# A change to a kernel

A Trainium2 kernel in raw Bass. Each change is traced through the code before it is run; then its result is given, and at the end why.

## The inputs

The reference program's inputs, by name, type and shape:

~~~text
x: float32 [4, 256, 256]
ctx_512: float32 [4, 256, 64]
L0_attn_Wq: float32 [256, 256]
L0_attn_Wk: float32 [256, 256]
L0_attn_Wv: float32 [256, 256]
L0_attn_Wo: float32 [256, 256]
L0_attn_rms_w: float32 [256]
L0_xattn_W_k: float32 [64, 64]
L0_xattn_b_k: float32 [64]
L0_xattn_ln_gamma: float32 [256]
L0_xattn_ln_beta: float32 [256]
L0_ffn_Wr: float32 [256, 8]
L0_ffn_We: float32 [8, 256, 256]
L0_ffn_be: float32 [8, 256]
~~~

## The kernel

This version passes the check below. Parts that the changes do not touch are left out, as marked.

~~~python
from contextlib import ExitStack
import numpy as np
import concourse.bass as bass
from concourse import mybir
F32 = mybir.dt.float32
F32R = mybir.dt.float32r
U32 = mybir.dt.uint32
ALU = mybir.AluOpType
ACT = mybir.ActivationFunctionType
AX_X = mybir.AxisListType.X
P = 128
B, T, D = 4, 256, 256
TILES = T // P
KC = D // P
H, DH = 16, 16
GROUPS = H * DH // P
PAIRS = 4
QUADS = H // 4
ROT = DH // 4
DC = 64
E, TOP = 8, 2
UNITS = TILES * E // 2
EARLY = 6
LN_EPS, RMS_EPS, SIM_EPS = 1e-5, 1e-5, 1e-6
SIM_SCALE = T ** -0.5
FRONT_STEPS, BACK_STEPS = 2, 16
C_IDENT = 0
C_COS = C_IDENT + P
C_SIN = C_COS + TILES * ROT
C_KDEC = C_SIN + TILES * 2 * ROT
C_QDEC = C_KDEC + H
C_PICK = C_QDEC + GROUPS * P
C_BLOCK = C_PICK + 4
C_IOTA = C_BLOCK + P
C_ALL = C_IOTA + E
def shape_constants():
    f = np.float32
    start = 2.0 ** (-2.0 ** (-(np.log2(H) - 3)))
    slopes = np.array([start * start ** i for i in range(H)], f)
    r = np.exp(-slopes.astype(np.float64))
    pos = np.arange(P)
    c = np.zeros((P, C_ALL), f)
    c[:, C_IDENT:C_IDENT + P] = np.eye(P, dtype=f)
    freq = (f(1.0 / 1024.0) ** np.linspace(0.0, 1.0, ROT, dtype=f)).astype(f)
    theta = (np.arange(T, dtype=f)[:, None] * freq[None, :]).astype(f).astype(np.float64)
    cos = np.cos(theta).reshape(TILES, P, ROT).transpose(1, 0, 2)
    sin = np.sin(theta).reshape(TILES, P, ROT).transpose(1, 0, 2)
    c[:, C_COS:C_SIN] = cos.reshape(P, -1)
    c[:, C_SIN:C_KDEC] = np.stack([sin, -sin], axis=2).reshape(P, -1)
    c[:, C_KDEC:C_QDEC] = r[None, :] ** (P - 1.0 - pos[:, None])
    head_of_row = np.arange(P) // DH
    for g in range(GROUPS):
        c[:, C_QDEC + g * P:C_QDEC + (g + 1) * P] = r[g * 8 + head_of_row][:, None] ** (pos[None, :] + 1.0)
    c[:, C_PICK:C_BLOCK] = (head_of_row[:, None] % 4) == np.arange(4)[None, :]
    c[:, C_BLOCK:C_IOTA] = head_of_row[:, None] == head_of_row[None, :]
    c[:, C_IOTA:] = np.arange(E)[None, :]
    diff = pos[None, :] - pos[:, None]
    decay = np.where(diff[:, None, :] >= 0, r[None, :, None] ** np.maximum(diff, 0)[:, None, :], 0.0)
    return c, decay.astype(f).reshape(P, H * P)
class Count:
    def __init__(self, each):
        self.each, self.n, self.i = each, 0, 0
    def begin(self, i):
        self.i, self.n = i, 0
    def tick(self):
        self.n += 1
        return 1
    def now(self):
        return self.i * self.each + self.n
def decoder_layer(nc, x, ctx, wq, wk, wv, wo, rms_w, w_k, b_k, ln_gamma, ln_beta, wr, we, be,
                  consts, decay, out):
    with ExitStack() as stack:
        def sb(name, shape, dt=F32):
            return stack.enter_context(nc.sbuf_tensor(name, shape, dt))
        def sem(name):
            return stack.enter_context(nc.semaphore(name))
        cst = sb("cst", [P, C_ALL])
        dec = sb("dec", [P, H, P])
        w_qkv = sb("w_qkv", [P, KC, 3 * D])
        w_qkv_s = [sb(f"w_qkv_{n}", [P, KC, 3 * D], F32R) for n in ("hi", "lo")]
        w_o = sb("w_o", [P, KC, D])
# ... lines 82 to 96 left out
        ident = cst[:, C_IDENT:C_IDENT + P]
# ... lines 98 to 109 left out
        qk = sb("qk", [P, TILES, 2 * D])
        rot_a = sb("rot_a", [P, TILES, 2 * H, 2, ROT])
        rot_b = sb("rot_b", [P, TILES, 2 * H, 2, ROT])
        vpad = sb("vpad", [P, TILES, H, 2 * DH])
        qx = sb("qx", [P, TILES, GROUPS, 4, P])
        kT = sb("kT", [P, TILES, GROUPS, P])
        kd = sb("kd", [P, D])
        qd = sb("qd", [P, GROUPS, P])
        state = sb("state", [P, GROUPS, P])
        probs = sb("probs", [P, TILES, H, P])
        attT = sb("attT", [P, TILES, GROUPS, P])
        sqT = sb("sqT", [P, TILES, GROUPS, P])
        rms_ve = sb("rms_ve", [P, TILES])
# ... lines 123 to 150 left out
        biases = sb("biases", [P, TILES, D])
        acc = sb("acc", [P, TILES, D])
        outb = sb("outb", [P, TILES, D])
        bank = [stack.enter_context(nc.psum_tensor(f"bank{n}", [P, 512], F32)) for n in range(6)]
        ebank = [stack.enter_context(nc.psum_tensor(f"ebank{n}", [P, 512], F32)) for n in range(2)]
        def is_last(b):
            return isinstance(b, int) and b == B - 1
        def biases_after(b):
            return 8 if isinstance(b, int) and b >= B - 2 else 12
        def expert_bank(b, u):
            if isinstance(b, int) and b == B - 2 and u >= EARLY:
                return bank[5 if u == 6 else 0]
            return bank[u] if 2 <= u < (EARLY if is_last(b) else 4) else ebank[(u + 1) % 2]
        s_x, s_ctx = sem("x_loaded"), sem("ctx_loaded")
        s_cst, s_dec, s_wo, s_wx, s_bx, s_gb, s_wr, s_be = (
            sem(f"{n}_loaded") for n in ("consts", "decay", "wo", "wctx", "bctx", "gamma_beta", "wr", "be"))
# ... lines 167 to 183 left out
        s_rb, s_rot, s_kd = sem("rotary_cross_terms"), sem("rotated"), sem("k_decayed")
        s_qkT_ps, s_qkT, s_qd = sem("qkT_in_psum"), sem("qkT_on_sbuf"), sem("q_decayed")
        s_st_ps, s_st = sem("state_in_psum"), sem("state_masked")
        s_sc_ps, s_sc = sem("scores_in_psum"), sem("scores_decayed")
        s_at_ps, s_at = sem("attention_in_psum"), sem("attention_on_sbuf")
# ... lines 189 to 195 left out
        s_gate_s = sem("gate_parts_ready")
# ... lines 197 to 199 left out
        s_ex, s_exd = sem("expert_pair_in_psum"), sem("expert_products_added")
        s_st0, s_st1 = sem("tile0_stored"), sem("tile1_stored")
        block = stack.enter_context(nc.Block())
        def passes(eng, body):
            body(0, True, False, False)
            body(1, True, True, False)
            with eng.Fori(2, B) as i:
                body(i, True, True, True)
            body(B, False, True, True)
            body(B + 1, False, False, True)
        @block.sync
        def _(sp):
            def load_x(i):
                sp.dma_start(xin[:], x[i].rearrange("(t p) d -> p t d", p=P)).then_inc(s_x, 16)
            load_x(0)
            for n, w in enumerate((wq, wk, wv)):
                sp.dma_start(w_qkv[:, :, n * D:(n + 1) * D], w.rearrange("(c p) n -> p c n", p=P)).then_inc(s_wqkv[n], 16)
            for t in range(TILES):
                sp.dma_start(b_ctx[t * DC:(t + 1) * DC], b_k.rearrange("(p a) -> p a", a=1)).then_inc(s_bx, 16)
            sp.dma_start(dec[:], decay.rearrange("p (h n) -> p h n", h=H)).then_inc(s_dec, 16)
            sp.dma_start(w_o[:], wo.rearrange("(c p) n -> p c n", p=P)).then_inc(s_wo, 16)
            for c in range(KC):
                sp.dma_start(rms_col[:, c:c + 1], rms_w[c * P:(c + 1) * P].rearrange("(p a) -> p a", a=1)).then_inc(s_wo, 16)
            for c in range(KC):
                sp.dma_start(w_e[:, c].rearrange("p (e f) -> p e f", e=E),
                             we.rearrange("e (c p) f -> p c e f", p=P)[:, c]).then_inc(s_we[c], 16)
            sp.dma_start(gam[:], ln_gamma.partition_broadcast(P)).then_inc(s_gb, 16)
            sp.dma_start(bet[:], ln_beta.partition_broadcast(P)).then_inc(s_gb, 16)
            sp.dma_start(w_r[:], wr.rearrange("(c p) e -> p c e", p=P)).then_inc(s_wr, 16)
            sp.wait_ge(s_const, 5)
            for k in range(3):
                sp.dma_start(b_e[32 * k:32 * k + E], be).then_inc(s_be, 16)
            def body(i, front, back, experts):
                if front and back:
                    sp.wait_ge(s_norm[0], TILES * i)
                    sp.wait_ge(s_xres, i)
                    load_x(i)
                    sp.wait_ge(s_c_ps, 3 * (i - 1) + 1)
                    sp.dma_start(cin[:], ctx[i].rearrange("(t p) d -> p t d", p=P)).then_inc(s_ctx, 16)
                if experts:
                    b = i - 2
                    for t, done in ((0, s_st0), (1, s_st1)):
                        sp.wait_ge(s_exd, TILES * E * (b + 1) - 1 + t)
                        sp.dma_start(out[b].rearrange("(t p) d -> p t d", p=P)[:, t, :], outb[:, t, :]).then_inc(done, 16)
            passes(sp, body)
            sp.wait_ge(s_st0, 16 * B)
            sp.wait_ge(s_st1, 16 * B)
        @block.gpsimd
        def _(pool):
            nc.gpsimd.memset(nhalf[:], -0.5).then_inc(s_const, 1)
            nc.gpsimd.memset(onescol[:], 1.0).then_inc(s_const, 1)
            nc.gpsimd.memset(vpad[:], 0.0).then_inc(s_const, 1)
            nc.gpsimd.memset(b_e[:], 0.0).then_inc(s_const, 1)
            nc.gpsimd.memset(gate_s[:].bitcast(F32), 0.0).then_inc(s_const, 1)
            pool.wait_ge(s_const, 5)
            def rsqrt(dst, src, i, ready, done, each=1):
                pool.wait_ge(ready, each * (i + 1))
                nc.gpsimd.tensor_tensor(dst[:], src[:], nhalf[:], ALU.pow).then_inc(done, 1)
            def body(i, front, back, experts):
                if back:
                    rsqrt(rs[1], ve[1], i - 1, s_var[1], s_rstd[1])
                if front:
                    rsqrt(rs[0], ve[0], i, s_var[0], s_rstd[0])
                if experts:
                    pool.wait_ge(s_gb_sb, i - 1)
                    pool.wait_ge(s_exd, TILES * E * (i - 2) + biases_after(i - 2))
                    nc.gpsimd.tensor_tensor(acc[:], acc[:], biases[:], ALU.add).then_inc(s_acc, 1)
                if back:
                    rsqrt(rs[3], ve[3], i - 1, s_sv, s_sr)
                for t in range(TILES if front else 0):
                    pool.wait_ge(s_qk, TILES * i + t + 1)
                    v = qk[:, t, :].rearrange("p (h a r) -> p h a r", a=2, r=DH // 2)
                    for a in range(2):
                        at = C_SIN + (t * 2 + a) * ROT
                        sin = cst[:, at:at + ROT].unsqueeze(1).to_broadcast([P, 2 * H, ROT])
                        nc.gpsimd.tensor_tensor(rot_b[:, t, :, a, :], v[:, :, 1 - a, 0:ROT], sin,
                                                ALU.mult).then_inc(s_rb, 1)
                if front:
                    pool.wait_ge(s_rot, TILES * i + 1)
                    kdec = cst[:, C_KDEC:C_KDEC + H].unsqueeze(2).to_broadcast([P, H, DH])
                    nc.gpsimd.tensor_tensor(kd[:].rearrange("p (h d) -> p h d", h=H),
                                            qk[:, 0, D:].rearrange("p (h d) -> p h d", h=H), kdec,
                                            ALU.mult).then_inc(s_kd, 1)
                if back:
                    rsqrt(rs[2], ve[2], i - 1, s_var[2], s_rstd[2])
                if front and not back:
                    pool.wait_ge(s_hi, 2)
                    nc.gpsimd.tensor_tensor(w_e_s[1][:, 0], w_e[:, 0], w_e_s[0][:, 0].bitcast(F32),
                                            ALU.subtract).then_inc(s_lo, 1)
                if front:
                    rsqrt(rms_rs, rms_ve, i, s_rms_var, s_rms_rstd, TILES)
            passes(pool, body)
        @block.scalar
        def _(act):
            act.dma_start(cst[:], consts).then_inc(s_cst, 16)
            act.wait_ge(s_const, 1)
            act.activation(act_warm[:], nhalf[:], ACT.Exp)
# ... lines 297 to 300 left out
            def body(i, front, back, experts):
# ... lines 302 to 304 left out
                def high_weights(n):
                    act.wait_ge(s_wqkv[n], 16)
                    act.copy(w_qkv_s[0][:, :, n * D:(n + 1) * D], w_qkv[:, :, n * D:(n + 1) * D]).then_inc(s_wqkv_hi, 1)
                def transposed(n, b, banks, dst):
                    for t in range(TILES):
                        act.wait_ge(s_nT_ps[n], TILES * b + t + 1)
                        act.copy(dst[:, :, t * P:(t + 1) * P],
                                 banks[t][:, 0:D].rearrange("p (c n) -> p c n", c=KC)).then_inc(s_nT[n], 1)
                def queries_keys(t):
                    act.wait_ge(s_qkv_ps, TILES * i + t + 1)
                    act.copy(qk[:, t, :], bank[t][:]).then_inc(s_qk, 1)
                def values(t):
                    vp = vpad[:, t].rearrange("p (k a) n -> p k (a n)", a=2)
                    for a in range(2):
                        o = nc.scalar.copy(vp[:, :, a * 48:a * 48 + DH],
                                           bank[2 + t][:, 0:D].rearrange("p (k a n) -> p k a n", a=2, n=DH)[:, :, a, :])
                    o.then_inc(s_v, 1)
                def normalize_similarities(t):
                    act.activation(z[:, t], sim_banks[t][:, 0:T], ACT.Identity, bias=sim_b[:, t:t + 1],
                                   scale=rs[3][:, t:t + 1]).then_inc(s_z, 1)
                def softmax_exp(t):
                    act.wait_ge(s_nm, TILES * j + t + 1)
                    act.activation(ez[:, t], zb[:, t], ACT.Exp, bias=nmax[:, t:t + 1],
                                   accum_out=esum[:, t:t + 1]).then_inc(s_ez, 1)
                def head_queries(t):
                    act.wait_ge(s_qkT_ps, TILES * i + t + 1)
                    act.copy(kT[:, t], bank[t][:, D:].rearrange("p (g n) -> p g n", g=GROUPS))
                    for k in range(4):
                        o = act.activation(qx[:, t, :, k, :], bank[t][:, 0:D].rearrange("p (g n) -> p g n", g=GROUPS),
                                           ACT.Copy, scale=cst[:, C_PICK + k:C_PICK + k + 1])
                    o.then_inc(s_qkT, 1)
                def attention_out(t):
                    act.wait_ge(s_at_ps, TILES * i + t + 1)
                    src = bank[t][:, 0:D].rearrange("p (g n) -> p g n", g=GROUPS)
                    act.activation(sqT[:, t], src, ACT.Square)
                    act.copy(attT[:, t], src).then_inc(s_at, 1)
                if back:
                    transposed(1, j, bank[4:6], pT)
                if front and not back:
# ... lines 344 to 402 left out
                if back:
# ... lines 404 to 406 left out
                    if experts:
                        act.wait_ge(s_acc, i - 1)
                    act.copy(biases[:], bank[1][:].rearrange("p (t n) -> p t n", t=TILES)).then_inc(s_gb_sb, 1)
            passes(act, body)
        @block.vector
        def _(dve):
            vf, vb = Count(FRONT_STEPS), Count(BACK_STEPS)
            def ln_stats(n, src, ready):
                for t in range(TILES):
                    nc.vector.bn_stats(stats[n][:, t, :], src(t))
                dve.drain()
                for t in range(TILES):
                    nc.vector.bn_aggr(mv[n][:, t, :], stats[n][:, t, :])
                dve.drain()
                nc.vector.tensor_scalar(ve[n][:], mv[n][:, :, 1], SIM_EPS if n == 3 else LN_EPS, None,
                                        ALU.add).then_inc(ready, 1)
            def ln_apply(n, src, b):
                dve.wait_ge(s_rstd[n], b + 1)
                for t in range(TILES):
                    nc.vector.tensor_scalar(norm[n][:, t, :], src[:, t, :], mv[n][:, t, 0:1], rs[n][:, t:t + 1],
                                            ALU.subtract, ALU.mult).then_inc(s_norm[n], 1)
            def low_parts(n, b, banks, dst):
                for t in range(TILES):
                    dve.wait_ge(s_nT[n], TILES * b + t + 1)
                    cols = slice(t * P, (t + 1) * P)
                    nc.vector.tensor_tensor(dst[1][:, :, cols], banks[t][:, 0:D].rearrange("p (c n) -> p c n", c=KC),
                                            dst[0][:, :, cols].bitcast(F32), ALU.subtract).then_inc(s_nT_lo[n], 1)
# ... lines 434 to 452 left out
            def body(i, front, back, experts):
# ... lines 454 to 458 left out
                def low_weights(n):
                    dve.wait_ge(s_wqkv_hi, n + 1)
                    nc.vector.tensor_tensor(w_qkv_s[1][:, :, n * D:(n + 1) * D], w_qkv[:, :, n * D:(n + 1) * D],
                                            w_qkv_s[0][:, :, n * D:(n + 1) * D].bitcast(F32),
                                            ALU.subtract).then_inc(s_wqkv_lo, 1)
# ... lines 464 to 483 left out
                def residual2(t):
                    dve.wait_ge(s_ez, TILES * j + t + 1)
                    nc.vector.reciprocal(rsum[:, t:t + 1], esum[:, t:t + 1]).then_inc(v_back, vb.tick())
                    dve.wait_ge(v_back, vb.now())
                    nc.vector.scalar_tensor_tensor(out=x2[:, t, :], in0=ez[:, t], scalar=rsum[:, t:t + 1],
                                                   in1=x1[:, t, :], op0=ALU.mult, op1=ALU.add).then_inc(s_x2, 1)
                def decay_scores(t):
                    for n in range(QUADS):
                        dve.wait_ge(s_sc_ps, QUADS * (TILES * i + t) + n + 1)
                        nc.vector.tensor_tensor(probs[:, t, 4 * n:4 * n + 4, :],
                                                bank[2 + n][:].rearrange("p (h n) -> p h n", h=4),
                                                dec[:, 4 * n:4 * n + 4, :], ALU.mult).then_inc(s_sc, 1)
                def route():
                    dve.wait_ge(s_lg, i)
                    lgp = ln3_banks[0][:, 0:TILES * 2 * E].rearrange("p (t n e) -> p t e n", n=2, e=E)
                    nc.vector.tensor_reduce(lg[:], lgp, AX_X, ALU.add).then_inc(s_lg_read, 1)
                    dve.drain()
                    for t in range(TILES):
                        nc.vector.max(top[:, t, :], lg[:, t, :]).then_inc(v_back, vb.tick())
                    dve.wait_ge(v_back, vb.now())
                    nc.vector.tensor_tensor(gdiff[:], top[:, :, 1], top[:, :, 0], ALU.subtract).then_inc(s_gd, 1)
                    for t in range(TILES):
                        nc.vector.max_index(idx[:, t, :], top[:, t, :], lg[:, t, :]).then_inc(v_back, vb.tick())
                    dve.wait_ge(v_back, vb.now())
                    nc.vector.tensor_copy(idxf[:], idx[:, :, 0:TOP]).then_inc(v_back, vb.tick())
                    dve.wait_ge(v_back, vb.now())
                    iota = cst[:, C_IOTA:C_IOTA + E].unsqueeze(1).to_broadcast([P, TILES, E])
                    for k in range(TOP):
                        nc.vector.tensor_tensor(onehot[:, k], iota, idxf[:, :, k:k + 1].to_broadcast([P, TILES, E]),
                                                ALU.is_equal)
                    dve.wait_ge(s_ge, i)
                    nc.vector.tensor_scalar(gden[:], gexp[:], 1.0, None, ALU.add).then_inc(v_back, vb.tick())
                    dve.wait_ge(v_back, vb.now())
                    nc.vector.reciprocal(gw[:, 0, :], gden[:]).then_inc(v_back, vb.tick())
                    dve.wait_ge(v_back, vb.now())
                    nc.vector.tensor_tensor(gw[:, 1, :], gexp[:], gw[:, 0, :], ALU.mult).then_inc(v_back, vb.tick())
                    dve.wait_ge(v_back, vb.now())
                    for k in range(TOP):
                        nc.vector.tensor_tensor(gpart[:, k], onehot[:, k],
                                                gw[:, k, :].unsqueeze(2).to_broadcast([P, TILES, E]),
                                                ALU.mult).then_inc(v_back, vb.tick())
                    dve.wait_ge(v_back, vb.now())
                    nc.vector.tensor_tensor(gate[:], gpart[:, 0], gpart[:, 1], ALU.add).then_inc(s_gate, 1)
                    dve.wait_ge(s_gate, i)
                    nc.vector.tensor_copy(gate_s[:, :, 0:E], gate[:]).then_inc(v_back, vb.tick())
                    nc.vector.tensor_copy(gate_s[:, :, 64:64 + E], gate[:]).then_inc(v_back, vb.tick())
                    dve.wait_ge(v_back, vb.now())
                    nc.vector.tensor_tensor(gate_s[:, :, 32:32 + E], gate[:], gate_s[:, :, 0:E].bitcast(F32),
                                            ALU.subtract).then_inc(s_gate_s, 1)
                def late(steady=None, last=None):
                    q = steady if front else last
                    if experts and q is not None:
                        add_units(i - 2, q)
# ... lines 537 to 586 left out
                if front:
                    if not back:
                        dve.wait_ge(s_dec, 16)
                    decay_scores(0)
                    dve.wait_ge(s_qkT, TILES * i + 2)
                    if back:
                        dve.wait_ge(s_at_ps, TILES * i)
                    nc.vector.tensor_tensor(qd[:], bank[1][:, 0:D].rearrange("p (g n) -> p g n", g=GROUPS),
                                            cst[:, C_QDEC:C_QDEC + D].rearrange("p (g n) -> p g n", g=GROUPS),
                                            ALU.mult).then_inc(s_qd, 1)
                if back:
                    low_parts(2, j, ln3_banks, h3T)
                if front:
                    dve.wait_ge(s_st_ps, i + 1)
                    nc.vector.tensor_tensor(state[:], bank[0][:, 0:D].rearrange("p (g n) -> p g n", g=GROUPS),
                                            cst[:, C_BLOCK:C_BLOCK + P].unsqueeze(1).to_broadcast([P, GROUPS, P]),
                                            ALU.mult).then_inc(s_st, 1)
                if front and not back:
                    dve.wait_ge(s_be_hi, 1)
                    nc.vector.tensor_tensor(b_e_s[64:96], b_e[64:96], b_e_s[64:96].bitcast(F32), ALU.subtract).then_inc(s_be_lo, 1)
                    dve.wait_ge(s_hi, 1)
                    nc.vector.tensor_tensor(w_r_s[:, :, 1, :], w_r[:], w_r_s[:, :, 0, :].bitcast(F32), ALU.subtract).then_inc(s_lo, 1)
                if front:
                    decay_scores(1)
                if back:
                    route()
                if front and not back:
                    dve.wait_ge(s_hi, 3)
# ... lines 615 to 621 left out
                if front:
# ... lines 623 to 628 left out
                    for t in range(TILES):
                        dve.wait_ge(s_y, TILES * i + t + 1)
                        nc.vector.scalar_tensor_tensor(out=x1[:, t, :], in0=bank[2 + t][:, 0:D],
                                                       scalar=rms_rs[:, t:t + 1], in1=xres[:, t, :],
                                                       op0=ALU.mult, op1=ALU.add).then_inc(s_x1, 1)
                assert (not front or vf.n == vf.each) and (not back or vb.n == vb.each), (vf.n, vb.n)
            passes(dve, body)
        @block.tensor
        def _(pe):
            pe.wait_ge(s_cst, 16)
            def split_product(dst, a, b, a_cols, b_cols):
                parts = [(0, 0), (1, 0), (0, 1)]
                for n, (ka, kb) in enumerate(parts):
                    for c in range(KC):
                        mm = pe.matmul(dst, a[ka][:, c, a_cols], b[kb][:, c, b_cols],
                                       start=(n == 0 and c == 0), stop=(n == 2 and c == KC - 1))
                return mm
            def keep_clock(n, dst):
                for _ in range(n):
                    pe.matmul(dst[:], ident, cst[:, 0:512], start=True, stop=True)
            def transposes(n, b, banks):
                for t in range(TILES):
                    pe.wait_ge(s_norm[n], TILES * b + t + 1)
                    for c in range(KC):
                        mm = pe.transpose(banks[t][:, c * P:(c + 1) * P], norm[n][:, t, c * P:(c + 1) * P], ident)
                    mm.then_inc(s_nT_ps[n], 1)
            def body(i, front, back, experts):
# ... lines 656 to 659 left out
                def expert_unit(b, u):
                    q, t = divmod(u, TILES)
                    if is_last(b):
                        if u < 2:
                            pe.wait_ge(s_exd, TILES * E * (b - 1) + 8 + 3 + t)
                        elif u == 2:
                            pe.wait_ge(s_lg_read, b + 1)
                        elif u >= EARLY:
                            pe.wait_ge(s_exd, TILES * E * b + 3 + t)
                    elif u == 1:
                        pe.wait_ge(s_lg_read, b + 1)
                    elif u in (2, 3):
                        pe.wait_ge(s_x1, TILES * (b + 1) + t + 1)
                    elif isinstance(b, int) and b == B - 2 and u >= EARLY:
                        pass
                    elif u >= 4:
                        pe.wait_ge(s_exd, TILES * E * b + (0 if u < 6 else 8) + 3 + t)
                    split_product(expert_bank(b, u)[:], h3T, w_e_s, slice(t * P, (t + 1) * P),
                                  slice(2 * q * D, 2 * (q + 1) * D)).then_inc(s_ex, 1)
                def qkv(t):
# ... lines 680 to 686 left out
                    elif back:
                        pe.wait_ge(s_z, TILES * i)
                    split_product(bank[2 + t][:, 0:D], h1T, w_qkv_s, cols, slice(2 * D, 3 * D)).then_inc(s_qkv_ps, 1)
                def scores(t):
                    pe.wait_ge(s_v, TILES * (i + 1))
                    pe.wait_ge(s_qkT, TILES * i + t + 1)
                    for g in range(GROUPS):
                        for half in range(2):
                            n = 2 * g + half
                            if t > 0:
                                pe.wait_ge(s_sc, QUADS * (TILES * i + t - 1) + n + 1)
                            rows = slice(64 * half, 64 * half + 64)
                            pe.matmul(bank[2 + n][:], kT[rows, t, g, :], qx[rows, t, g, :, :],
                                      start=True, stop=True).then_inc(s_sc_ps, 1)
                def state_product():
                    pe.wait_ge(s_kd, i + 1)
                    for g in range(GROUPS):
                        vg = vpad[:, 0].rearrange("p (k a) n -> p k (a n)", a=2)[:, g * PAIRS:(g + 1) * PAIRS]
                        vg = vg.rearrange("p k (u n) -> p k u n", n=DH)[:, :, 0:4:3, :]
                        mm = pe.matmul(bank[0][:, g * P:(g + 1) * P], kd[:, g * P:(g + 1) * P], vg,
                                       start=True, stop=True)
                    mm.then_inc(s_st_ps, 1)
                def attend(t):
                    if t == 0:
                        pe.wait_ge(s_st, i + 1)
                    else:
                        pe.wait_ge(s_qd, i + 1)
                    for g in range(GROUPS):
                        for par in range(2):
                            for q in range(PAIRS):
                                h = g * 8 + q * 2 + par
                                if h % 4 == 0:
                                    pe.wait_ge(s_sc, QUADS * (TILES * i + t) + h // 4 + 1)
                                mm = pe.matmul(bank[t][32 * q:32 * q + 32, g * P:(g + 1) * P], vpad[:, t, h, :],
                                               probs[:, t, h, :],
                                               start=(par == 0), stop=(par == 1 and t == 0))
                        if t == 1:
                            for q in range(PAIRS):
                                mm = pe.matmul(bank[t][32 * q:32 * q + 32, g * P:(g + 1) * P],
                                               state[:, g, 32 * q:32 * q + 32], qd[:, g, :], start=False, stop=True)
                    mm.then_inc(s_at_ps, 1)
                def project(t):
                    pe.wait_ge(s_at, TILES * i + t + 1)
                    for g in range(GROUPS):
                        mm = pe.matmul(bank[4 + t][:, 0:1], sqT[:, t, g, :], onescol[:],
                                       start=(g == 0), stop=(g == GROUPS - 1))
                    mm.then_inc(s_ss, 1)
                    for g in range(GROUPS):
                        mm = pe.matmul(bank[2 + t][:, 0:D], attT[:, t, g, :], w_o[:, g, :],
                                       start=(g == 0), stop=(g == GROUPS - 1))
                    mm.then_inc(s_y, 1)
                def late(steady=(), last=()):
                    for u in (steady if front else last) if experts else ():
                        if back or u >= EARLY:
                            expert_unit(i - 2, u)
# ... lines 742 to 813 left out
                        pe.wait_ge(s_z, TILES * i)
                        keep_clock(1, bank[1])
                if front:
                    state_product()
                    scores(1)
                if back:
                    pe.wait_ge(s_lo, 1 + KC)
                    for t in range(TILES):
                        pe.wait_ge(s_nT_lo[2], TILES * j + t + 1)
                        for n in range(2):
                            for c in range(KC):
                                w = w_r_s[:, c] if n == 0 else w_r_s[:, c, 0]
                                dst = ln3_banks[0][:, t * 2 * E:(t * 2 + 2 - n) * E]
                                mm = pe.matmul(dst, h3T[n][:, c, t * P:(t + 1) * P], w,
                                               start=(n == 0 and c == 0), stop=(n == 1 and c == KC - 1))
                    mm.then_inc(s_lg, 1)
                if front:
                    attend(0)
                    attend(1)
                    pe.wait_ge(s_wo_scaled, KC)
                    project(0)
                elif back:
                    for u in range(3):
                        expert_unit(j, u)
                if back:
                    pe.wait_ge(s_be_lo, 1)
                    if not front:
                        pe.wait_ge(s_exd, TILES * E * j)
                    pe.wait_ge(s_gate_s, i)
                    for t in range(TILES):
                        mm = pe.transpose(bank[0][:, t * P:(t + 1) * P], gate_s[:, t, :].bitcast(F32), ident)
                    mm.then_inc(s_gT_ps, 1)
                if front:
                    project(1)
                elif back:
                    expert_unit(j, 3)
                if back:
                    pe.wait_ge(s_gT, i)
                    for t in range(TILES):
                        mm = pe.matmul(bank[1][:, t * D:(t + 1) * D], gateT[:, t * P:(t + 1) * P], b_e_s[:],
                                       start=True, stop=True)
                    mm.then_inc(s_gb_ps, 1)
                if back and not front:
                    for u in range(4, EARLY):
                        expert_unit(j, u)
            passes(pe, body)
_INS = ["x", "ctx_512", "L0_attn_Wq", "L0_attn_Wk", "L0_attn_Wv", "L0_attn_Wo", "L0_attn_rms_w",
        "L0_xattn_W_k", "L0_xattn_b_k", "L0_xattn_ln_gamma", "L0_xattn_ln_beta",
        "L0_ffn_Wr", "L0_ffn_We", "L0_ffn_be"]
def kernel(**inputs):
# ... lines 864 to 867 left out
    small, decay = shape_constants()
    named = [(name, inputs[name]) for name in _INS] + [("consts", small), ("decay", decay)]
    for name, value in named:
        a = np.ascontiguousarray(value)
        arrays[f"in_{name}"] = a
        args.append(nc.dram_tensor(f"in_{name}", a.shape, mybir.dt.from_np(a.dtype), kind="ExternalInput").ap())
    args.append(nc.dram_tensor("out_0", (B, T, D), F32, kind="ExternalOutput").ap())
# ... lines 875 to 878 left out
~~~

## The check

Each version is built for the chip and then run in the instruction-level simulator with its race detector on. The run must end, and the outputs must be finite and agree with the reference within bounds. A version can fail by a data race, a semaphore race, a deadlock, NaN or inf, wrong values, a read of memory that it has not written, or a refusal by the build. The simulator fills memory that was never written with NaN and refuses most reads of bytes that still belong to an earlier tile.

## Change 1, to the kernel above

~~~diff
--- before.py
+++ after.py
@@ -15,7 +15,9 @@
 H, DH = 16, 16
 GROUPS = H * DH // P
 PAIRS = 4
-QUADS = H // 4
+CH = 64
+HALVES = P // CH
+STATES = 3
 ROT = DH // 4
 DC = 64
 E, TOP = 8, 2
@@ -28,10 +30,10 @@
 C_COS = C_IDENT + P
 C_SIN = C_COS + TILES * ROT
 C_KDEC = C_SIN + TILES * 2 * ROT
-C_QDEC = C_KDEC + H
-C_PICK = C_QDEC + GROUPS * P
-C_BLOCK = C_PICK + 4
-C_IOTA = C_BLOCK + P
+C_QDEC = C_KDEC + STATES * H
+C_PICK = C_QDEC + GROUPS * CH
+C_BLOCK = C_PICK + 2
+C_IOTA = C_BLOCK + 2 * DH
 C_ALL = C_IOTA + E
 def shape_constants():
     f = np.float32
@@ -47,16 +49,19 @@
     sin = np.sin(theta).reshape(TILES, P, ROT).transpose(1, 0, 2)
     c[:, C_COS:C_SIN] = cos.reshape(P, -1)
     c[:, C_SIN:C_KDEC] = np.stack([sin, -sin], axis=2).reshape(P, -1)
-    c[:, C_KDEC:C_QDEC] = r[None, :] ** (P - 1.0 - pos[:, None])
+    for v in range(STATES):
+        c[:, C_KDEC + v * H:C_KDEC + (v + 1) * H] = r[None, :] ** np.maximum(CH * (v + 1) - 1.0 - pos[:, None], 0)
+    c[CH:, C_KDEC:C_KDEC + H] = 0.0
     head_of_row = np.arange(P) // DH
     for g in range(GROUPS):
-        c[:, C_QDEC + g * P:C_QDEC + (g + 1) * P] = r[g * 8 + head_of_row][:, None] ** (pos[None, :] + 1.0)
-    c[:, C_PICK:C_BLOCK] = (head_of_row[:, None] % 4) == np.arange(4)[None, :]
-    c[:, C_BLOCK:C_IOTA] = head_of_row[:, None] == head_of_row[None, :]
+        c[:, C_QDEC + g * CH:C_QDEC + (g + 1) * CH] = r[g * 8 + head_of_row][:, None] ** (pos[None, :CH] + 1.0)
+    c[:, C_PICK:C_BLOCK] = (head_of_row[:, None] % 2) == np.arange(2)[None, :]
+    c[:, C_BLOCK:C_IOTA] = (head_of_row[:, None] % 2) == (np.arange(2 * DH) // DH)[None, :]
     c[:, C_IOTA:] = np.arange(E)[None, :]
-    diff = pos[None, :] - pos[:, None]
-    decay = np.where(diff[:, None, :] >= 0, r[None, :, None] ** np.maximum(diff, 0)[:, None, :], 0.0)
-    return c, decay.astype(f).reshape(P, H * P)
+    diff = (pos[None, :CH] - pos[:, None] % CH)[:, None, :]
+    head = np.arange(GROUPS)[None, :, None] * 8 + np.arange(PAIRS)[:, None, None] * 2 + np.arange(2)[None, None, :]
+    decay = np.where(diff >= 0, r[head.reshape(-1)][None, :, None] ** np.maximum(diff, 0), 0.0)
+    return c, decay.astype(f).reshape(P, H * CH)
 class Count:
     def __init__(self, each):
         self.each, self.n, self.i = each, 0, 0
@@ -75,7 +80,7 @@
         def sem(name):
             return stack.enter_context(nc.semaphore(name))
         cst = sb("cst", [P, C_ALL])
-        dec = sb("dec", [P, H, P])
+        dec = sb("dec", [P, PAIRS, GROUPS * 2 * CH])
         w_qkv = sb("w_qkv", [P, KC, 3 * D])
         w_qkv_s = [sb(f"w_qkv_{n}", [P, KC, 3 * D], F32R) for n in ("hi", "lo")]
         w_o = sb("w_o", [P, KC, D])
@@ -111,12 +116,12 @@
         rot_a = sb("rot_a", [P, TILES, 2 * H, 2, ROT])
         rot_b = sb("rot_b", [P, TILES, 2 * H, 2, ROT])
         vpad = sb("vpad", [P, TILES, H, 2 * DH])
-        qx = sb("qx", [P, TILES, GROUPS, 4, P])
+        qx = sb("qx", [P, TILES, GROUPS, 2, P])
         kT = sb("kT", [P, TILES, GROUPS, P])
-        kd = sb("kd", [P, D])
-        qd = sb("qd", [P, GROUPS, P])
-        state = sb("state", [P, GROUPS, P])
-        probs = sb("probs", [P, TILES, H, P])
+        kd = sb("kd", [P, STATES + 1, D])
+        qd = sb("qd", [P, TILES, GROUPS, P])
+        state = sb("state", [P, STATES * GROUPS, 2 * DH])
+        probs = sb("probs", [P, TILES, PAIRS, GROUPS * 2 * CH])
         attT = sb("attT", [P, TILES, GROUPS, P])
         sqT = sb("sqT", [P, TILES, GROUPS, P])
         rms_ve = sb("rms_ve", [P, TILES])
@@ -151,7 +156,8 @@
         biases = sb("biases", [P, TILES, D])
         acc = sb("acc", [P, TILES, D])
         outb = sb("outb", [P, TILES, D])
-        bank = [stack.enter_context(nc.psum_tensor(f"bank{n}", [P, 512], F32)) for n in range(6)]
+        banks = stack.enter_context(nc.psum_tensor("bank", [P, 6, 512], F32))
+        bank = [banks[:, n, :] for n in range(6)]
         ebank = [stack.enter_context(nc.psum_tensor(f"ebank{n}", [P, 512], F32)) for n in range(2)]
         def is_last(b):
             return isinstance(b, int) and b == B - 1
@@ -200,10 +206,10 @@
         s_ex, s_exd = sem("expert_pair_in_psum"), sem("expert_products_added")
         s_st0, s_st1 = sem("tile0_stored"), sem("tile1_stored")
         block = stack.enter_context(nc.Block())
-        def passes(eng, body):
+        def passes(body):
             body(0, True, False, False)
             body(1, True, True, False)
-            with eng.Fori(2, B) as i:
+            for i in range(2, B):
                 body(i, True, True, True)
             body(B, False, True, True)
             body(B + 1, False, False, True)
@@ -216,7 +222,7 @@
                 sp.dma_start(w_qkv[:, :, n * D:(n + 1) * D], w.rearrange("(c p) n -> p c n", p=P)).then_inc(s_wqkv[n], 16)
             for t in range(TILES):
                 sp.dma_start(b_ctx[t * DC:(t + 1) * DC], b_k.rearrange("(p a) -> p a", a=1)).then_inc(s_bx, 16)
-            sp.dma_start(dec[:], decay.rearrange("p (h n) -> p h n", h=H)).then_inc(s_dec, 16)
+            sp.dma_start(dec[:], decay.rearrange("p (r n) -> p r n", r=PAIRS)).then_inc(s_dec, 16)
             sp.dma_start(w_o[:], wo.rearrange("(c p) n -> p c n", p=P)).then_inc(s_wo, 16)
             for c in range(KC):
                 sp.dma_start(rms_col[:, c:c + 1], rms_w[c * P:(c + 1) * P].rearrange("(p a) -> p a", a=1)).then_inc(s_wo, 16)
@@ -241,7 +247,7 @@
                     for t, done in ((0, s_st0), (1, s_st1)):
                         sp.wait_ge(s_exd, TILES * E * (b + 1) - 1 + t)
                         sp.dma_start(out[b].rearrange("(t p) d -> p t d", p=P)[:, t, :], outb[:, t, :]).then_inc(done, 16)
-            passes(sp, body)
+            passes(body)
             sp.wait_ge(s_st0, 16 * B)
             sp.wait_ge(s_st1, 16 * B)
         @block.gpsimd
@@ -275,10 +281,16 @@
                         nc.gpsimd.tensor_tensor(rot_b[:, t, :, a, :], v[:, :, 1 - a, 0:ROT], sin,
                                                 ALU.mult).then_inc(s_rb, 1)
                 if front:
+                    kdec = cst[:, C_KDEC:C_QDEC].rearrange("p (v h) -> p v h", v=STATES)
                     pool.wait_ge(s_rot, TILES * i + 1)
-                    kdec = cst[:, C_KDEC:C_KDEC + H].unsqueeze(2).to_broadcast([P, H, DH])
-                    nc.gpsimd.tensor_tensor(kd[:].rearrange("p (h d) -> p h d", h=H),
-                                            qk[:, 0, D:].rearrange("p (h d) -> p h d", h=H), kdec,
+                    for v in range(STATES):
+                        nc.gpsimd.tensor_tensor(kd[:, v].rearrange("p (h d) -> p h d", h=H),
+                                                qk[:, 0, D:].rearrange("p (h d) -> p h d", h=H),
+                                                kdec[:, v].unsqueeze(2).to_broadcast([P, H, DH]), ALU.mult)
+                    pool.wait_ge(s_rot, TILES * i + 2)
+                    nc.gpsimd.tensor_tensor(kd[:, STATES].rearrange("p (h d) -> p h d", h=H),
+                                            qk[:, 1, D:].rearrange("p (h d) -> p h d", h=H),
+                                            kdec[:, 0].unsqueeze(2).to_broadcast([P, H, DH]),
                                             ALU.mult).then_inc(s_kd, 1)
                 if back:
                     rsqrt(rs[2], ve[2], i - 1, s_var[2], s_rstd[2])
@@ -288,7 +300,7 @@
                                             ALU.subtract).then_inc(s_lo, 1)
                 if front:
                     rsqrt(rms_rs, rms_ve, i, s_rms_var, s_rms_rstd, TILES)
-            passes(pool, body)
+            passes(body)
         @block.scalar
         def _(act):
             act.dma_start(cst[:], consts).then_inc(s_cst, 16)
@@ -329,15 +341,15 @@
                 def head_queries(t):
                     act.wait_ge(s_qkT_ps, TILES * i + t + 1)
                     act.copy(kT[:, t], bank[t][:, D:].rearrange("p (g n) -> p g n", g=GROUPS))
-                    for k in range(4):
+                    for k in range(2):
                         o = act.activation(qx[:, t, :, k, :], bank[t][:, 0:D].rearrange("p (g n) -> p g n", g=GROUPS),
                                            ACT.Copy, scale=cst[:, C_PICK + k:C_PICK + k + 1])
                     o.then_inc(s_qkT, 1)
                 def attention_out(t):
-                    act.wait_ge(s_at_ps, TILES * i + t + 1)
-                    src = bank[t][:, 0:D].rearrange("p (g n) -> p g n", g=GROUPS)
-                    act.activation(sqT[:, t], src, ACT.Square)
-                    act.copy(attT[:, t], src).then_inc(s_at, 1)
+                    act.wait_ge(s_at_ps, i + 1)
+                    src = banks[:, 0:HALVES, 0:D].rearrange("p c (t g n) -> p t g c n", t=TILES, g=GROUPS)[:, t]
+                    act.activation(sqT[:, t].rearrange("p g (c n) -> p g c n", c=HALVES), src, ACT.Square)
+                    act.copy(attT[:, t].rearrange("p g (c n) -> p g c n", c=HALVES), src).then_inc(s_at, 1)
                 if back:
                     transposed(1, j, bank[4:6], pT)
                 if front and not back:
@@ -407,7 +419,7 @@
                     if experts:
                         act.wait_ge(s_acc, i - 1)
                     act.copy(biases[:], bank[1][:].rearrange("p (t n) -> p t n", t=TILES)).then_inc(s_gb_sb, 1)
-            passes(act, body)
+            passes(body)
         @block.vector
         def _(dve):
             vf, vb = Count(FRONT_STEPS), Count(BACK_STEPS)
@@ -488,11 +500,20 @@
                     nc.vector.scalar_tensor_tensor(out=x2[:, t, :], in0=ez[:, t], scalar=rsum[:, t:t + 1],
                                                    in1=x1[:, t, :], op0=ALU.mult, op1=ALU.add).then_inc(s_x2, 1)
                 def decay_scores(t):
-                    for n in range(QUADS):
-                        dve.wait_ge(s_sc_ps, QUADS * (TILES * i + t) + n + 1)
-                        nc.vector.tensor_tensor(probs[:, t, 4 * n:4 * n + 4, :],
-                                                bank[2 + n][:].rearrange("p (h n) -> p h n", h=4),
-                                                dec[:, 4 * n:4 * n + 4, :], ALU.mult).then_inc(s_sc, 1)
+                    dve.wait_ge(s_sc_ps, TILES * i + t + 1)
+                    for n in range(2):
+                        two = slice(2 * n, 2 * n + 2)
+                        nc.vector.tensor_tensor(probs[:, t, two], banks[:, 2 + 2 * n:4 + 2 * n, 0:GROUPS * 2 * CH],
+                                                dec[:, two], ALU.mult).then_inc(s_sc, 1)
+                def decay_queries(t):
+                    dve.wait_ge(s_qkT, TILES * i + t + 1)
+                    at = CH if t == 0 else 0
+                    qdec = cst[:, C_QDEC:C_PICK].rearrange("p (g n) -> p g n", g=GROUPS)
+                    src = bank[t][:, 0:D].rearrange("p (g n) -> p g n", g=GROUPS)
+                    for h in range(t ^ 1, HALVES):
+                        cols = slice(h * CH, (h + 1) * CH)
+                        o = nc.vector.tensor_tensor(qd[:, t, :, cols], src[:, :, cols], qdec, ALU.mult)
+                    o.then_inc(s_qd, 1)
                 def route():
                     dve.wait_ge(s_lg, i)
                     lgp = ln3_banks[0][:, 0:TILES * 2 * E].rearrange("p (t n e) -> p t e n", n=2, e=E)
@@ -588,19 +609,12 @@
                     if not back:
                         dve.wait_ge(s_dec, 16)
                     decay_scores(0)
-                    dve.wait_ge(s_qkT, TILES * i + 2)
                     if back:
-                        dve.wait_ge(s_at_ps, TILES * i)
-                    nc.vector.tensor_tensor(qd[:], bank[1][:, 0:D].rearrange("p (g n) -> p g n", g=GROUPS),
-                                            cst[:, C_QDEC:C_QDEC + D].rearrange("p (g n) -> p g n", g=GROUPS),
-                                            ALU.mult).then_inc(s_qd, 1)
+                        dve.wait_ge(s_at_ps, i)
+                    decay_queries(0)
+                    decay_queries(1)
                 if back:
                     low_parts(2, j, ln3_banks, h3T)
-                if front:
-                    dve.wait_ge(s_st_ps, i + 1)
-                    nc.vector.tensor_tensor(state[:], bank[0][:, 0:D].rearrange("p (g n) -> p g n", g=GROUPS),
-                                            cst[:, C_BLOCK:C_BLOCK + P].unsqueeze(1).to_broadcast([P, GROUPS, P]),
-                                            ALU.mult).then_inc(s_st, 1)
                 if front and not back:
                     dve.wait_ge(s_be_hi, 1)
                     nc.vector.tensor_tensor(b_e_s[64:96], b_e[64:96], b_e_s[64:96].bitcast(F32), ALU.subtract).then_inc(s_be_lo, 1)
@@ -608,6 +622,10 @@
                     nc.vector.tensor_tensor(w_r_s[:, :, 1, :], w_r[:], w_r_s[:, :, 0, :].bitcast(F32), ALU.subtract).then_inc(s_lo, 1)
                 if front:
                     decay_scores(1)
+                    dve.wait_ge(s_st_ps, i + 1)
+                    block = cst[:, C_BLOCK:C_IOTA].unsqueeze(1).to_broadcast([P, STATES * GROUPS, 2 * DH])
+                    nc.vector.tensor_tensor(state[:], bank[0][:, 0:STATES * GROUPS * 2 * DH].rearrange(
+                        "p (k n) -> p k n", n=2 * DH), block, ALU.mult).then_inc(s_st, 1)
                 if back:
                     route()
                 if front and not back:
@@ -632,7 +650,7 @@
                                                        scalar=rms_rs[:, t:t + 1], in1=xres[:, t, :],
                                                        op0=ALU.mult, op1=ALU.add).then_inc(s_x1, 1)
                 assert (not front or vf.n == vf.each) and (not back or vb.n == vb.each), (vf.n, vb.n)
-            passes(dve, body)
+            passes(body)
         @block.tensor
         def _(pe):
             pe.wait_ge(s_cst, 16)
@@ -644,8 +662,8 @@
                                        start=(n == 0 and c == 0), stop=(n == 2 and c == KC - 1))
                 return mm
             def keep_clock(n, dst):
-                for _ in range(n):
-                    pe.matmul(dst[:], ident, cst[:, 0:512], start=True, stop=True)
+                for _ in range(2 * n):
+                    pe.matmul(dst[:, 0:256], ident, cst[:, 0:256], start=True, stop=True)
             def transposes(n, b, banks):
                 for t in range(TILES):
                     pe.wait_ge(s_norm[n], TILES * b + t + 1)
@@ -690,40 +708,53 @@
                 def scores(t):
                     pe.wait_ge(s_v, TILES * (i + 1))
                     pe.wait_ge(s_qkT, TILES * i + t + 1)
+                    if t > 0:
+                        pe.wait_ge(s_sc, 2 * (TILES * i + t))
                     for g in range(GROUPS):
-                        for half in range(2):
-                            n = 2 * g + half
-                            if t > 0:
-                                pe.wait_ge(s_sc, QUADS * (TILES * i + t - 1) + n + 1)
-                            rows = slice(64 * half, 64 * half + 64)
-                            pe.matmul(bank[2 + n][:], kT[rows, t, g, :], qx[rows, t, g, :, :],
-                                      start=True, stop=True).then_inc(s_sc_ps, 1)
+                        for c in range(HALVES):
+                            half = slice(c * CH, (c + 1) * CH)
+                            for r in range(PAIRS):
+                                rows = slice(32 * r, 32 * r + 32)
+                                mm = pe.matmul(bank[2 + r][half, g * P:(g + 1) * P], kT[rows, t, g, half],
+                                               qx[rows, t, g, :, half], start=True, stop=True)
+                    mm.then_inc(s_sc_ps, 1)
                 def state_product():
                     pe.wait_ge(s_kd, i + 1)
-                    for g in range(GROUPS):
-                        vg = vpad[:, 0].rearrange("p (k a) n -> p k (a n)", a=2)[:, g * PAIRS:(g + 1) * PAIRS]
-                        vg = vg.rearrange("p k (u n) -> p k u n", n=DH)[:, :, 0:4:3, :]
-                        mm = pe.matmul(bank[0][:, g * P:(g + 1) * P], kd[:, g * P:(g + 1) * P], vg,
-                                       start=True, stop=True)
+                    pe.wait_ge(s_qd, TILES * (i + 1))
+                    for t, v, n in ((0, 0, 0), (0, 1, 1), (0, 2, 2), (1, STATES, 2)):
+                        for g in range(GROUPS):
+                            for q in range(PAIRS):
+                                pair = vpad[:, t].rearrange("p (k a) n -> p k (a n)", a=2)[:, g * PAIRS + q]
+                                pair = pair.rearrange("p (u n) -> p u n", n=DH)[:, 0:4:3, :]
+                                at = (n * GROUPS + g) * 2 * DH
+                                first_mm = n < 2 or (v == 2 and g == 0)
+                                mm = pe.matmul(bank[0][32 * q:32 * q + 32, at:at + 2 * DH],
+                                               kd[:, v, g * P + 32 * q:g * P + 32 * q + 32], pair,
+                                               start=first_mm, stop=(n < 2 or (v != 2 and g == GROUPS - 1)))
                     mm.then_inc(s_st_ps, 1)
-                def attend(t):
-                    if t == 0:
-                        pe.wait_ge(s_st, i + 1)
-                    else:
-                        pe.wait_ge(s_qd, i + 1)
-                    for g in range(GROUPS):
-                        for par in range(2):
+                def attend():
+                    pe.wait_ge(s_sc, 2 * TILES * (i + 1))
+                    pe.wait_ge(s_st, i + 1)
+                    for t in range(TILES):
+                        for g in range(GROUPS):
+                            cols = slice((t * GROUPS + g) * CH, (t * GROUPS + g + 1) * CH)
+                            for par in range(2):
+                                at = slice((2 * g + par) * CH, (2 * g + par + 1) * CH)
+                                for c in range(HALVES):
+                                    half = slice(c * CH, (c + 1) * CH)
+                                    for q in range(PAIRS):
+                                        pe.matmul(bank[c][32 * q:32 * q + 32, cols],
+                                                  vpad[half, t, g * 8 + q * 2 + par, :], probs[half, t, q, at],
+                                                  start=(t == 0 and g == 0 and par == 0), stop=False)
+                    for n in range(STATES):
+                        t, c = divmod(n + 1, HALVES)
+                        for g in range(GROUPS):
+                            cols = slice((t * GROUPS + g) * CH, (t * GROUPS + g + 1) * CH)
                             for q in range(PAIRS):
-                                h = g * 8 + q * 2 + par
-                                if h % 4 == 0:
-                                    pe.wait_ge(s_sc, QUADS * (TILES * i + t) + h // 4 + 1)
-                                mm = pe.matmul(bank[t][32 * q:32 * q + 32, g * P:(g + 1) * P], vpad[:, t, h, :],
-                                               probs[:, t, h, :],
-                                               start=(par == 0), stop=(par == 1 and t == 0))
-                        if t == 1:
-                            for q in range(PAIRS):
-                                mm = pe.matmul(bank[t][32 * q:32 * q + 32, g * P:(g + 1) * P],
-                                               state[:, g, 32 * q:32 * q + 32], qd[:, g, :], start=False, stop=True)
+                                rows = slice(32 * q, 32 * q + 32)
+                                mm = pe.matmul(bank[c][rows, cols], state[rows, n * GROUPS + g, :],
+                                               qd[rows, t, g, c * CH:(c + 1) * CH], start=False,
+                                               stop=(n > 0 and g == GROUPS - 1))
                     mm.then_inc(s_at_ps, 1)
                 def project(t):
                     pe.wait_ge(s_at, TILES * i + t + 1)
@@ -814,8 +845,8 @@
                         pe.wait_ge(s_z, TILES * i)
                         keep_clock(1, bank[1])
                 if front:
+                    scores(1)
                     state_product()
-                    scores(1)
                 if back:
                     pe.wait_ge(s_lo, 1 + KC)
                     for t in range(TILES):
@@ -828,8 +859,7 @@
                                                start=(n == 0 and c == 0), stop=(n == 1 and c == KC - 1))
                     mm.then_inc(s_lg, 1)
                 if front:
-                    attend(0)
-                    attend(1)
+                    attend()
                     pe.wait_ge(s_wo_scaled, KC)
                     project(0)
                 elif back:
@@ -856,7 +886,7 @@
                 if back and not front:
                     for u in range(4, EARLY):
                         expert_unit(j, u)
-            passes(pe, body)
+            passes(body)
 _INS = ["x", "ctx_512", "L0_attn_Wq", "L0_attn_Wk", "L0_attn_Wv", "L0_attn_Wo", "L0_attn_rms_w",
         "L0_xattn_W_k", "L0_xattn_b_k", "L0_xattn_ln_gamma", "L0_xattn_ln_beta",
         "L0_ffn_Wr", "L0_ffn_We", "L0_ffn_be"]
~~~

### Trace

1. Hunks in order.
- Constants: chunks of 64, `STATES = 3`, narrower `cst`, `dec` laid out by pair.
- Buffers: `qx`, `kd`, `qd`, `state`, `probs` reshaped. Six PSUM tensors become one `banks`; `bank[n]` is a view.
- `Fori` becomes Python `range`.
- GpSimd: four `kd` writes, a second `s_rot` wait.
- ScalarE: two picks; `attention_out` reads banks 0 and 1 after `s_at_ps` reaches `i + 1`.
- VectorE: two-bank `decay_scores`, `decay_queries`, state masking moved after `decay_scores(1)`.
- TensorE: `keep_clock` 256 wide; new `scores`, `state_product`, `attend`; `scores(1)` before `state_product`.

2. Does `cst` cover every read? Offsets are COS 128, SIN 136, KDEC 152, QDEC 200, PICK 328, BLOCK 330, IOTA 362, ALL 370. `keep_clock` reads 0:256, and its old 512 would have overrun; two half-width matmuls now replace each one. All columns come from `shape_constants`. In bounds.

3. Do loop indices change special cases? `range(2, 4)` gives integers b = 0 and 1. `is_last` needs 3, and `biases_after` and `expert_bank` test for 2, met at i = 4. Python loop values alter none of those branches. The local `block = cst[...]` is inside `body`, so the decorator's `block` survives.

4. Score layout. For r = 3, g = 1, c = 1, `kT` rows 96:128 and keys 64:128 give M = 64 at partition 64, N = 128, in `bank[5][64:128, 128:256]`. Start 96 is an allowed row tile. Bank 2 + r always sees row tile r, so different row tiles do not share a score bank. Columns are g, parity, query. `dec` uses head `g*8 + r*2 + parity`, the same order, and PICK keeps the matching half of 32 rows. VectorE reads `[P, 2, 256]` across two banks as its one PSUM tensor input; the other operand is SBUF. Shapes agree.

5. Score counts. `s_sc_ps` rises once per tile and `s_sc` twice. At i = 0, `scores(1)` waits for 2 and `attend` for 4; at i = 2 these are 10 and 12; at i = 3, 14 and 16. Tile 0 products are finished before tile 1 overwrites banks 2 to 5.

6. Query decay. `range(t ^ 1, 2)` writes only half 1 for t = 0 and both halves for t = 1. Attend reads (t, c) = (0,1), (1,0), (1,1). The unwritten `qd[:, 0, :, 0:64]` is never read. Two `s_qd` increments per pass meet `TILES * (i + 1)`. `state_product` waits for that before replacing bank 0, and `scores(1)` has already waited for ScalarE's `s_qkT`. `dve.wait_ge(s_at_ps, i)` protects `qd` and, later on that queue, `state` from the preceding attend.

7. State accumulation. n = 0 and 1 have a single start per g and quadrant. For n = 2, start at v = 2, g = 0 clears the bank bits; g = 1 finds clear bits and overwrites; v = 3 adds to both. The Trainium skill's PSUM page gives exactly that bank × quadrant rule. Decay exponents 63, 127, 191 minus position match the three chunk boundaries, with v = 0 rows 64 onward zeroed. The fourth product uses tile 1 with the v = 0 decay. Correct sums.

8. Attend accumulation. The first start for each c, q clears its quadrant; later column ranges overwrite, second parities add, and states add to (0,1), (1,0), (1,1). Bank 0 stops at n = 1, g = 1 and bank 1 at n = 2, g = 1. Values match the chunk recurrence. Do state products from row tile 32q collide with 64-row intra products? For n = 0, q = 0, bank 1 sees rows 0:32 after rows 64:128. The skill reports collisions for different row tiles of one tiling mode; these modes differ, so this remains a risk, not a finding.

9. `kd` production. The last GpSimd write carries `s_kd`; each Q7 core is FIFO, so that completion covers the three earlier products. `s_rot` at 2i + 2 covers tile 1 before its read, and both `rot_b` tiles already precede it on the Pool queue. PE's later qkv follows `state_product`, which bounds reuse. No visible cycle.

10. Output banks. Previously `attention_out(0)` read bank 0 and `attention_out(1)` bank 1. Now `banks[:, 0:HALVES, 0:D]`, selected by t, makes both calls read both banks. For t = 1 the columns are 128:256 in bank 0 and bank 1. Which later PE write must await the second call?

11. In pass i = 1, PE runs `attend()`, then `project(0)`, whose `pe.wait_ge(s_at, TILES * i + t + 1)` requires 3. This proves only `attention_out(0)` complete. Next come `pe.wait_ge(s_be_lo, 1)`, `pe.wait_ge(s_gate_s, i)` and `pe.transpose(bank[0][:, t * P:(t + 1) * P], ...)` over columns 0:256. `project(1)`, which requires `s_at` 4, follows those transposes. At i = 2 and 3 the values 5 versus 6 and 7 versus 8 repeat it.

12. Could `s_gate_s` close the gap? `route` needs `s_lg`, raised before attend, and `s_ge` from ScalarE. It names no `s_at`. The ScalarE line raising `s_ge` is left out; only placement after both attention copies would order this indirectly. Its inputs `s_lg` and `s_gd` do not depend on attend, so the printed dependencies allow an earlier gate. No printed wait orders the bank 0 read at tile 1 before the transpose. The skill calls a TensorE write against a ScalarE access of one bank × quadrant a collision.

13. Bank 1 afterwards: the bias matmuls follow `project(1)`, hence `s_at` 2i + 2. That reuse is safe; the old bank 0 bound alone became one read too early.

14. First pass: attend now needs `decay_scores(1)`, which follows `s_be_hi` and `s_hi` waits. Their ScalarE producers are left out, so a possible cycle cannot be established.

15. Forecast: the leading fault is the bank 0 transpose beside the second attention read, first possible at i = 1. Arithmetic and counts otherwise agree. The unseen place of `s_ge` is the main reservation; mixed row tiles and the unseen first-pass order rank lower. A data race is expected.

Verdict before the run: it fails with a data race (chance of passing: 27 in 100).

### Result

The version failed with a data race.

~~~text
PsumBankConflict: PSUM bank conflict (core 0): PE WRITE(bank) and the earlier Activation READ(bank) both use PSUM bank 0, partitions 0-31, and nothing orders them: the earlier instruction is Activation instruction #67 and engine PE is only synchronized with Activation instructions through #65.
Prior Instruction I-328 : ACT TensorCopy out=[dt.float32@attT_set+256:[[512, 128], [1, 256]]] in=[dt.float32@bank_set+128:[[3072, 128], [64, 2], [512, 2], [1, 64]]]  update:S[attention_on_sbuf]++1
Current Instruction I-1732 :  PE Matmult wait:S[gate_parts_ready]>=1 out=[dt.float32@bank_set:[[3072, 128], [1, 128]]] in=[dt.float32@cst_set:[[370, 128], [1, 128]], dt.float32@gate_parts_set:[[256, 128], [1, 128]]] start_tensor_calc=True stop_tensor_calc=True is_transpose=True tile_size=(128, 128) tile_position=(0, 0) 
~~~

## Trying a fix

Step 11 found it: Activation #67 is pass 1's second `attT` copy, I-1732 the gate transpose, and PE's knowledge ends at #65. A repair can require `s_at` 4 before the bank 0 write; waiting there also leaves `project(0)` early.

~~~diff
--- before.py
+++ after.py
@@ -870,4 +870,6 @@
                     if not front:
                         pe.wait_ge(s_exd, TILES * E * j)
+                    else:
+                        pe.wait_ge(s_at, TILES * (i + 1))
                     pe.wait_ge(s_gate_s, i)
                     for t in range(TILES):
~~~

The wait asks for 4, 6 and 8 in passes 1, 2 and 3, so both two-bank reads end before the transposes. A deadlock would need the second copy queued behind work that needs the transposes; the message shows that copy done before I-1732, which speaks against it. The counts stay unchanged. Mixed row tiles in `attend` and later passes that the stopped run never reached are the remaining risks, and weigh lightly. Chance of passing: 85 in 100.

The patched version passed the check.

The pass confirms that the added wait orders the second attention copy before the gate transposes and closes no cycle, though ScalarE's queue order is partly left out; it proves nothing for a chip, where the patched version was not run. This cures the fault. It gives up any overlap of that copy with the transposes. Moving `project(1)` ahead of them would also order the copy, but that was not run, and whether banks 3 and 5 are free by then rests partly on left-out lines. With the added wait, the wait in `project(1)` is redundant in passes 1 to 3.

## Why change 1 failed

The deciding rule is in the Trainium skill's PSUM page: a TensorE write and a ScalarE read that overlap in one bank and quadrant raise an error, and the read mostly returns wrong data. A chip is exposed too, and an early transpose would overwrite unread attention. Before the change `attention_out(1)` read bank 1 alone, so the wait in `project(0)` covered every attention read of bank 0.

The trace in hindsight. Steps 10 to 12 decided it, and step 11's counts match the code. Step 12 rested on the left-out line that raises `s_ge`; the message settles that doubt, since the gate wait was met without ordering the second copy.

Step 14's possible cycle rested on left-out producers. The patched version ends with that order unchanged, so the doubt is closed for the simulator. Step 8's question about mixed row tiles in bank 1 is also unchanged there, and the pass does not settle it for a chip.

To carry over. When a change makes each of several reads span PSUM banks that were formerly one per read, check that every later write by another engine to a bank and quadrant is ordered, directly or through earlier waits, after all of the reads that touch it, not only after the one that used to own the bank.
